# A change to a kernel

A Trainium2 kernel in Tile for eight cores. Each change is traced through the code before it is run; then its result is given, and at the end why.

## The inputs

From the reference program:

~~~python
kernel_name = 'mk_perceiver_d1_seqx_r8_d2a0ea'
~~~

The reference program's inputs, by name, type and shape, before any split over the cores:

~~~text
x: bfloat16 [128, 32, 128]
ctx_768: bfloat16 [128, 257, 96]
L0_xattn_Wq: bfloat16 [128, 1024]
L0_xattn_Wk: bfloat16 [96, 1024]
L0_xattn_Wv: bfloat16 [96, 1024]
L0_xattn_Wo: bfloat16 [1024, 128]
L0_xattn_bo: bfloat16 [128]
L0_attn_mix_k: bfloat16 [1, 1, 128]
L0_attn_mix_v: bfloat16 [1, 1, 128]
L0_attn_mix_r: bfloat16 [1, 1, 128]
L0_attn_W_key: bfloat16 [128, 128]
L0_attn_W_value: bfloat16 [128, 128]
L0_attn_W_receptance: bfloat16 [128, 128]
L0_attn_W_output: bfloat16 [128, 128]
L0_attn_time_decay: bfloat16 [16]
L0_attn_time_first: bfloat16 [16]
L0_ffn_Wr: bfloat16 [8, 128]
L0_ffn_br: bfloat16 [8]
L0_ffn_W1: bfloat16 [8, 512, 128]
L0_ffn_b1: bfloat16 [8, 512]
L0_ffn_W2: bfloat16 [8, 128, 512]
L0_ffn_b2: bfloat16 [8, 128]
~~~

## The kernel

This version passes the check below.

~~~python
from concourse import mybir
from concourse.masks import make_identity
dt = mybir.dt
F = mybir.ActivationFunctionType
A = mybir.AluOpType
AX = mybir.AxisListType
BF, FP = dt.bfloat16, dt.float32
G = 2
NB = 8
SLOW = False
def input_shard_spec():
    ax = ("core_a", "core_b", "hbm")
    return {"x": (ax, None, None), "ctx_768": (ax, None, None)}
class K:
    pass
def load(tc, nc, ins, cp):
    k = K()
    V, S, T, P, D = nc.vector, nc.scalar, nc.tensor, nc.gpsimd, nc.sync
    def c(shape, d, name):
        return cp.tile(shape, d, name=name)
    k.c = c
    k.x = c([128, G, 2, 128], BF, "x_in")
    S.dma_start(out=k.x[:].rearrange("p a i c -> p a (i c)"),
                in_=ins["x"][:, :, :].flatten().rearrange("(a p ic) -> p a ic", a=G, p=128))
    k.wkT = c([128, 8, 96], BF, "wkT")
    k.wqT = c([128, 8, 128], BF, "wqT")
    k.wvT = c([128, 8, 96], BF, "wvT")
    D.dma_start_transpose(k.wkT[:], ins["L0_xattn_Wk"][:, :])
    D.dma_start_transpose(k.wqT[:], ins["L0_xattn_Wq"][:, :])
    k.ctx = c([128, 16, 2, 96], BF, "ctx_nat")
    k.clb = c([128, 16, 96], BF, "clb")
    S.dma_start(out=k.clb[:], in_=ins["ctx_768"][:, 256, :].partition_broadcast(128))
    for lo, hi in ((0, 4), (4, 16)):
        S.dma_start(out=k.ctx[:, lo:hi].rearrange("p b j e -> p b (j e)"),
                    in_=ins["ctx_768"][lo:hi, 0:256, :].rearrange("b (p j) e -> p b (j e)", j=2))
    S.preload_act_table_set("natural_log_exp_and_others")
    k.wo = c([128, 8, 128], BF, "wo")
    P.dma_start(out=k.wo[:], in_=ins["L0_xattn_Wo"][:, :].rearrange("(j p) c -> p j c", p=128))
    k.bo_b = c([128, 128], BF, "bo_b")
    P.dma_start(out=k.bo_b[:], in_=ins["L0_xattn_bo"][:].partition_broadcast(128))
    k.rwn = c([128, 4, 128], BF, "rwn")
    for n, w in enumerate(("W_key", "W_value", "W_receptance", "W_output")):
        P.dma_start(out=k.rwn[:, n, :], in_=ins["L0_attn_" + w][:, :])
    k.sm = c([48, 128], BF, "sm")
    for n, w in enumerate(("mix_k", "mix_v", "mix_r")):
        P.dma_start(out=k.sm[n:n + 1, :], in_=ins["L0_attn_" + w][0, :, :])
    P.dma_start(out=k.sm[3:35, :], in_=ins["L0_ffn_b1"][:, :].rearrange("e (c f) -> (e c) f", f=128))
    k.td = c([1, 2, 16], BF, "td")
    P.dma_start(out=k.td[:, 0, :], in_=ins["L0_attn_time_decay"][:].unsqueeze(0))
    P.dma_start(out=k.td[:, 1, :], in_=ins["L0_attn_time_first"][:].unsqueeze(0))
    k.wr = c([8, 129], BF, "wr")
    P.dma_start(out=k.wr[:, 0:128], in_=ins["L0_ffn_Wr"][:, :])
    P.dma_start(out=k.wr[:, 128:129], in_=ins["L0_ffn_br"][:].unsqueeze(1))
    k.b2 = c([8, 128], BF, "b2")
    P.dma_start(out=k.b2[:], in_=ins["L0_ffn_b2"][:, :])
    k.w1n = c([128, 32, 128], BF, "w1n")
    for q in range(4):
        D.dma_start(out=k.w1n[:, 8 * q:8 * q + 8, :],
                    in_=ins["L0_ffn_W1"][2 * q:2 * q + 2, :, :].rearrange("e (c f) d -> f (e c) d", f=128))
    return k
def setup(nc, k, ps):
    c = k.c
    V, S, T, P, D = nc.vector, nc.scalar, nc.tensor, nc.gpsimd, nc.sync
    wz = c([128, 512], BF, "wz")
    V.memset(wz[:], 0.0)
    warm = ps.tile([128, 512], FP, name="warm", tag="S", bufs=2)
    for _ in range(12):
        T.matmul(warm[:], lhsT=wz[:, 0:128], rhs=wz[:], start=True, stop=True)
    k.ident = c([128, 128], BF, "ident")
    make_identity(nc, k.ident[:])
    k.identf = c([128, 128], FP, "identf")
    P.tensor_copy(k.identf[:], k.ident[:])
    k.eps = c([128, 1], FP, "eps")
    V.memset(k.eps[:], 1e-5)
    k.ctxA = c([128, 16, 2, 128], BF, "ctxA")
    V.memset(k.ctxA[:, :, :, 96:128], 0.0)
    V.memset(k.ctxA[:, :, :, 96:97], 1.0)
    k.ctxT = c([128, 16, 2, 128], BF, "ctxT")
    k.M = c([128, 16, 128], BF, "M")
    V.memset(k.M[:, :, 96:128], 0.0)
    k.os = [c([128, 2, 4, 128], BF, f"os{n}") for n in range(3)]
    k.VO = c([128, 16, 128], BF, "VO")
    k.xn3 = [c([128, 2, 128], FP, f"xn3_{g}") for g in range(G)]
    k.x2T = [c([128, NB, 33], BF, f"x2T{g}") for g in range(G)]
    k.ekp = [c([128, NB, 33], FP, f"ekp{g}") for g in range(G)]
    k.ebp = [c([128, NB, 33], FP, f"ebp{g}") for g in range(G)]
def ctx_prep(nc, k, lo, hi):
    nc.gpsimd.tensor_tensor(k.ctxA[:, lo:hi, :, 0:96], k.ctx[:, lo:hi],
                            k.clb[:, lo:hi].unsqueeze(2).to_broadcast([128, hi - lo, 2, 96]), A.subtract)
    nc.sync.dma_start_transpose(k.ctxT[:, lo:hi].rearrange("e b j p -> e (b j) p"),
                                k.ctxA[:, lo:hi].rearrange("p b j e -> p (b j e)"))
def fold_q(nc, k, ps):
    for j in range(4):
        pm = ps.tile([128, 4, 96], FP, name="pm", tag="psO", bufs=2)
        for q in range(4):
            h = 2 * (4 * (j // 2) + q) + j % 2
            r0 = 64 * (h % 2)
            nc.tensor.matmul(pm[:, q, :], lhsT=k.wqT[r0:r0 + 64, h // 2, :], rhs=k.wkT[r0:r0 + 64, h // 2, :],
                             start=True, stop=True)
        dst = k.M[:, :, 0:96].rearrange("p (a q t) e -> p a t q e", a=2, t=2)[:, j // 2, j % 2]
        if j % 2:
            nc.scalar.activation(dst, pm[:], F.Copy, scale=0.125)
        else:
            nc.vector.tensor_scalar(dst, pm[:], 0.125, None, A.mult)
def fold_v(nc, k, ins, ps):
    nc.gpsimd.memset(k.VO[96:128], 0.0)
    nc.sync.dma_start_transpose(k.wvT[:], ins["L0_xattn_Wv"][:, :])
    for j in range(4):
        pm = ps.tile([96, 4, 128], FP, name="pvo", tag="mm", bufs=2)
        for q in range(4):
            h = 2 * (4 * (j // 2) + q) + j % 2
            r0 = 64 * (h % 2)
            nc.tensor.matmul(pm[:, q, :], lhsT=k.wvT[r0:r0 + 64, h // 2, :], rhs=k.wo[r0:r0 + 64, h // 2, :],
                             start=True, stop=True)
        dst = k.VO[0:96].rearrange("p (a q t) e -> p a t q e", a=2, t=2)[:, j // 2, j % 2]
        if j % 2:
            nc.scalar.activation(dst, pm[:], F.Copy)
        else:
            nc.vector.tensor_copy(dst, pm[:])
def os_pads(nc, k):
    for t in k.os:
        nc.gpsimd.memset(t[:, :, :, 96:128], 0.0)
def prep_rwkv(nc, k, ps):
    c = k.c
    V, S, T, P, D = nc.vector, nc.scalar, nc.tensor, nc.gpsimd, nc.sync
    k.xbo = c([128, G, 2, 128], FP, "xbo")
    P.tensor_tensor(k.xbo[:].rearrange("p a i c -> p (a i) c"), k.x[:].rearrange("p a i c -> p (a i) c"),
                    k.bo_b[:].unsqueeze(1).to_broadcast([128, 2 * G, 128]), A.add)
    rwT = c([128, 4, 128], BF, "rwT")
    D.dma_start_transpose(rwT[:], k.rwn[:].rearrange("o n c -> o (n c)"))
    k.woT = rwT[:, 3, :]
    smT = ps.tile([128, 48], BF, name="smT", tag="mm", bufs=2)
    T.transpose(smT[:, 0:35], k.sm[0:35, :], k.ident[0:35, 0:35])
    cols = c([128, 35], FP, "cols")
    V.tensor_copy(cols[:], smT[:, 0:35])
    k.b1c = cols[:, 3:35]
    om = c([128, 3], FP, "om")
    V.tensor_scalar(om[:], cols[:, 0:3], -1.0, 1.0, A.mult, A.add)
    k.wA = c([128, 3, 128], BF, "wA")
    k.wB = c([128, 3, 128], BF, "wB")
    for n in range(3):
        V.tensor_scalar(k.wA[:, n, :], rwT[:, n, :], cols[:, n:n + 1], None, A.mult)
        V.tensor_scalar(k.wB[:, n, :], rwT[:, n, :], om[:, n:n + 1], None, A.mult)
    tdr = c([1, 2, 16, 8], BF, "tdr")
    V.tensor_copy(tdr[:], k.td[:].unsqueeze(3).to_broadcast([1, 2, 16, 8]))
    one = c([1, 1], BF, "one")
    V.memset(one[:], 1.0)
    ptd = ps.tile([128, 2], FP, name="ptd", tag="mm", bufs=2)
    for n in range(2):
        T.matmul(ptd[:, n:n + 1], lhsT=tdr[:, n, :, :].rearrange("o h e -> o (h e)"), rhs=one[:],
                 start=True, stop=True)
    eu = c([128, 4], FP, "eu")
    S.activation(eu[:, 0:2], ptd[:], F.Exp)
    S.activation(eu[:, 2:3], eu[:, 0:1], F.Exp, scale=-1.0)
    k.wc = c([128, 3], FP, "wc")
    V.tensor_scalar(k.wc[:, 0:1], eu[:, 2:3], 1e-7, None, A.max)
    V.tensor_tensor(k.wc[:, 1:2], k.wc[:, 0:1], eu[:, 1:2], A.mult)
    V.tensor_scalar(k.wc[:, 2:3], k.wc[:, 0:1], 1e-6, None, A.mult)
    tio = c([128, 33], FP, "tio")
    P.iota(tio[:], [[1, 33]], base=0, channel_multiplier=0, allow_small_or_imprecise_dtypes=True)
    dec = c([128, 33], FP, "dec")
    V.tensor_scalar(dec[:], tio[:], eu[:, 0:1], 87.3, A.mult, A.is_le)
    V.tensor_scalar(dec[:], dec[:], k.wc[:, 0:1], None, A.mult)
    V.memset(dec[:, 0:1], 0.0)
    V.memset(dec[:, 32:33], 0.0)
    k.dec = c([128, NB, 33], FP, "dec8")
    P.tensor_copy(k.dec[:], dec[:].unsqueeze(1).to_broadcast([128, NB, 33]))
    k.blk = c([128, 128], BF, "blk")
    P.memset(k.blk[:], 1.0)
    bv = k.blk[:].rearrange("p (h e) -> p h e", e=8)
    P.affine_select(out=bv, in_=bv, pattern=[[-8, 16], [0, 8]], compare_op=A.is_ge, fill=0.0, base=0,
                    channel_multiplier=1)
    P.affine_select(out=bv, in_=bv, pattern=[[8, 16], [0, 8]], compare_op=A.is_ge, fill=0.0, base=7,
                    channel_multiplier=-1)
    for g in range(G):
        for t in (k.x2T[g], k.ekp[g], k.ebp[g]):
            P.memset(t[:, :, 0:1], 0.0)
def prep_ffn(nc, k, ins, ps):
    c = k.c
    V, S, T, P, D = nc.vector, nc.scalar, nc.tensor, nc.gpsimd, nc.sync
    k.w1T = c([128, 32, 128], BF, "w1T")
    k.w2T = c([128, 4, 1024], BF, "w2T")
    for q in range(4):
        D.dma_start_transpose(k.w2T[:, :, 256 * q:256 * q + 256],
                              ins["L0_ffn_W2"][2 * q:2 * q + 2, :, :].rearrange("e d f -> (e d) f"))
    w1m = c([128, 32, 128], BF, "w1m")
    for q in range(4):
        sl = slice(8 * q, 8 * q + 8)
        P.tensor_tensor(w1m[:, sl, 1:128], k.w1n[:, sl, 1:128],
                        k.w1n[:, sl, 0:1].to_broadcast([128, 8, 127]), A.subtract)
        P.tensor_copy(w1m[:, sl, 0], k.b1c[:, sl])
        D.dma_start_transpose(k.w1T[:, sl, :], w1m[:, sl, :].rearrange("f n d -> f (n d)"))
    wrm = c([8, 128], FP, "wrm")
    V.tensor_tensor(wrm[:], k.wr[:, 0:128], k.wr[:, 0:1].to_broadcast([8, 128]), A.subtract)
    V.tensor_copy(wrm[:, 0:1], k.wr[:, 128:129])
    pw = ps.tile([128, 8], FP, name="pw", tag="mm", bufs=2)
    T.transpose(pw[:], wrm[:], k.identf[0:8, 0:8])
    k.wrT = c([128, 8], FP, "wrT")
    V.tensor_copy(k.wrT[:], pw[:])
    k.rank = c([128, 8], FP, "rk")
    P.iota(k.rank[:], [[-1, 8]], base=8, channel_multiplier=0, allow_small_or_imprecise_dtypes=True)
    for g in range(G):
        P.memset(k.xn3[g][:, :, 0:1], 1.0)
def layernorm(nc, k, wp, src, dst, n, c0=0):
    V, S = nc.vector, nc.scalar
    st = wp.tile([128, n, 6], FP, name="st")
    mv = wp.tile([128, n, 2], FP, name="mv")
    for i in range(n):
        V.bn_stats(st[:, i, :], src[:, i, :])
        V.bn_aggr(mv[:, i, :], st[:, i, :])
    rs = wp.tile([128, n, 2], FP, name="rs")
    S.activation(rs[:, :, 0], mv[:, :, 1], F.Ln, bias=k.eps[:])
    S.activation(rs[:, :, 1], rs[:, :, 0], F.Exp, scale=-0.5)
    for i in range(n):
        V.tensor_scalar(dst[:, i, c0:], src[:, i, c0:], mv[:, i, 0:1], rs[:, i, 1:2], A.subtract, A.mult)
def qproj(nc, k, g, wp, ps):
    V, S, T, P = nc.vector, nc.scalar, nc.tensor, nc.gpsimd
    xn = wp.tile([128, 2, 128], BF, name="xn")
    layernorm(nc, k, wp, k.x[:, g], xn, 2)
    pt = ps.tile([128, 2, 128], BF, name="pt", tag="mm", bufs=2)
    for i in range(2):
        T.transpose(pt[:, i, :], xn[:, i, :], k.ident[:])
    xnT = wp.tile([128, 256], BF, name="xnT")
    V.tensor_copy(xnT[:], pt[:].rearrange("p i n -> p (i n)"))
    if g == 0:
        fold_q(nc, k, ps)
    q = wp.tile([128, 16, 2, 128], BF, name="q")
    for h2 in range(8):
        pq = ps.tile([128, 2, 256], FP, name="pq", tag="psO", bufs=2)
        for u in range(2):
            T.matmul(pq[:, u, :], lhsT=k.M[:, 2 * h2 + u, :], rhs=xnT[:], start=True, stop=True)
        dst = q[:, 2 * h2:2 * h2 + 2].rearrange("e h i p -> e h (i p)")
        if h2 % 2 == 0:
            S.activation(dst, pq[:], F.Copy)
        else:
            V.tensor_copy(dst, pq[:])
    return q
def attn(nc, k, g, wp, ps, slow, flags, q, hooks):
    V, S, T, P = nc.vector, nc.scalar, nc.tensor, nc.gpsimd
    OT = wp.tile([128, NB, 512], BF, name="OT")
    for bl in range(NB):
        b = g * NB + bl
        if bl in hooks:
            hooks[bl]()
        cs = slice(16 * bl, 16 * bl + 16)
        sT = ps.tile([128, 2, 512], FP, name="sT", tag="S", bufs=2)
        if slow:
            nm = wp.tile([128, 4], FP, name="nm")
            nmb = wp.tile([128, 4], BF, name="nmb")
            qb = wp.tile([128, 16, 2, 16], BF, name="qb")
            V.tensor_copy(qb[:], q[:, :, :, cs])
            qf = qb[:].rearrange("e h i p -> e (h i p)")
            for t in range(4):
                sn = ps.tile([128, 256], FP, name="sn", tag="mm", bufs=2)
                T.matmul(sn[:], lhsT=qf[:, 128 * t:128 * t + 128],
                         rhs=k.ctxT[:, b].rearrange("e j p -> e (j p)"), start=True, stop=True)
                V.tensor_reduce(nm[:, t:t + 1], sn[:], AX.X, A.max)
            V.tensor_scalar(nmb[:], nm[:], 0.0, -1.0, A.max, A.mult)
        for j in range(2):
            T.matmul(sT[:, j, :], lhsT=k.ctxT[:, b, j, :], rhs=q[:, :, :, cs], start=True, stop=not slow)
            if slow:
                for t in range(4):
                    T.matmul(sT[:, j, 128 * t:128 * t + 128], lhsT=nmb[:, t:t + 1].to_broadcast([128, 128]),
                             rhs=k.ident[:], start=False, stop=(t == 3))
        pT = wp.tile([128, 2, 512], BF, name="pT")
        if slow:
            S.activation(pT[:], sT[:], F.Exp)
        else:
            S.activation(pT[:], sT[:], F.Exp, accum_out=flags[:, b:b + 1])
        o = ps.tile([128, 4, 97], FP, name="o", tag="psO", bufs=2)
        for t in range(4):
            for j in range(2):
                T.matmul(o[:, t, :], lhsT=pT[:, j, 128 * t:128 * t + 128], rhs=k.ctxA[:, b, j, 0:97],
                         start=(t == 0 and j == 0), stop=(j == 1), skip_group_check=True)
        r = wp.tile([128, 4], FP, name="r")
        if slow:
            last = wp.tile([128, 4], FP, name="last")
            S.activation(last[:], nmb[:], F.Exp)
            V.tensor_tensor(r[:], o[:, :, 96], last[:], A.add)
        else:
            V.tensor_scalar(r[:], o[:, :, 96], 1.0, None, A.add)
        V.reciprocal(r[:], r[:])
        os = k.os[(b // 2) % 3]
        for t in range(4):
            V.scalar_tensor_tensor(os[:, bl % 2, t, 0:96], o[:, t, 0:96], r[:, t:t + 1], k.clb[:, b, :],
                                   A.mult, A.add)
        if bl % 2:
            nc.sync.dma_start_transpose(OT[:, bl - 1:bl + 1, :].rearrange("e b (t n) -> e (b t) n", t=4),
                                        os[:].rearrange("n b t e -> n (b t e)"))
    yT = ps.tile([128, 2, 128], FP, name="yT", tag="mm", bufs=2)
    OTv = OT[:].rearrange("e b (h i p) -> e h i b p", h=16, i=2)
    for h in range(16):
        T.matmul(yT[:].rearrange("c i (b p) -> c i b p", b=NB), lhsT=k.VO[:, h, :], rhs=OTv[:, h],
                 start=(h == 0), stop=(h == 15))
    yS = wp.tile([128, 2, 128], FP, name="yS")
    S.activation(yS[:], yT[:], F.Copy)
    y = ps.tile([128, 2, 128], FP, name="y", tag="mm", bufs=2)
    for i in range(2):
        T.transpose(y[:, i, :], yS[:, i, :], k.identf[:])
    x1 = wp.tile([128, 2, 128], FP, name="x1")
    V.tensor_tensor(x1[:], y[:], k.xbo[:, g], A.add)
    return x1
def rwkv(nc, k, g, wp, ps, x1):
    V, S, T, P = nc.vector, nc.scalar, nc.tensor, nc.gpsimd
    xn = wp.tile([128, 2, 128], BF, name="xn2")
    layernorm(nc, k, wp, x1, xn, 2)
    pt = ps.tile([128, 2, 128], BF, name="pt2", tag="mm", bufs=2)
    for i in range(2):
        T.transpose(pt[:, i, :], xn[:, i, :], k.ident[:])
    x2T, ekp, ebp = k.x2T[g], k.ekp[g], k.ebp[g]
    for i in range(2):
        V.tensor_copy(x2T[:, :, 1:33].rearrange("c b (p i) -> c b p i", i=2)[:, :, :, i],
                      pt[:, i, :].rearrange("c (b p) -> c b p", p=16))
    cur, prev = x2T[:, :, 1:33], x2T[:, :, 0:32]
    kv = ps.tile([128, 2, 256], FP, name="kv", tag="psO", bufs=2)
    pr = ps.tile([128, 256], FP, name="pr", tag="mm", bufs=2)
    for n, o in ((0, kv[:, 0, :]), (1, kv[:, 1, :]), (2, pr[:])):
        T.matmul(o, lhsT=k.wA[:, n, :], rhs=cur, start=True, stop=False)
        T.matmul(o, lhsT=k.wB[:, n, :], rhs=prev, start=False, stop=True)
    ek = wp.tile([128, 256], BF, name="ek")
    S.activation(ek[:], kv[:, 0, :], F.Exp)
    eb = ps.tile([128, 256], FP, name="eb", tag="mm", bufs=2)
    T.matmul(eb[:], lhsT=k.blk[:], rhs=ek[:], start=True, stop=True)
    V.tensor_tensor(ekp[:, :, 1:33], kv[:, 1, :].rearrange("c (b t) -> c b t", b=NB),
                    ek[:].rearrange("c (b t) -> c b t", b=NB), A.mult)
    S.activation(ebp[:, :, 1:33], eb[:].rearrange("c (b t) -> c b t", b=NB), F.Copy)
    rc = wp.tile([128, 256], FP, name="rc")
    V.tensor_scalar(rc[:], pr[:], -43.0, None, A.max)
    S.activation(rc[:], rc[:], F.Exp, scale=-1.0)
    S.activation(rc[:], rc[:], F.Ln, bias=1.0)
    S.activation(rc[:], rc[:], F.Exp, scale=-1.0)
    za = wp.tile([128, NB, 33], FP, name="za")
    zb = wp.tile([128, NB, 33], FP, name="zb")
    fl = lambda t: t[:].rearrange("c b t -> c (b t)")
    V.tensor_tensor_scan(fl(zb), fl(ebp), fl(k.dec), 0.0, A.add, A.mult)
    V.tensor_tensor_scan(fl(za), fl(ekp), fl(k.dec), 0.0, A.add, A.mult)
    v3 = lambda t: t[:].rearrange("c (b t) -> c b t", b=NB)
    den = wp.tile([128, 256], FP, name="den")
    num = wp.tile([128, 256], FP, name="num")
    V.scalar_tensor_tensor(v3(den), ebp[:, :, 1:33], k.wc[:, 1:2], zb[:, :, 0:32], A.mult, A.add)
    V.tensor_scalar(den[:], den[:], k.wc[:, 2:3], 2.0 ** -20, A.max, A.mult)
    S.activation(den[:], den[:], F.Ln)
    S.activation(den[:], den[:], F.Exp, scale=-1.0)
    V.scalar_tensor_tensor(v3(num), ekp[:, :, 1:33], k.wc[:, 1:2], za[:, :, 0:32], A.mult, A.add)
    V.scalar_tensor_tensor(num[:], num[:], 2.0 ** -20, rc[:], A.mult, A.mult)
    rw = wp.tile([128, 2, 128], BF, name="rw")
    V.tensor_tensor(rw[:], num[:].rearrange("c (q i) -> c i q", i=2), den[:].rearrange("c (q i) -> c i q", i=2),
                    A.mult)
    po = ps.tile([128, 2, 128], FP, name="po2", tag="mm", bufs=2)
    for i in range(2):
        T.matmul(po[:, i, :], lhsT=rw[:, i, :], rhs=k.woT, start=True, stop=True)
    x2 = wp.tile([128, 2, 128], FP, name="x2")
    V.tensor_tensor(x2[:], po[:], x1[:], A.add)
    return x2
def ffn(nc, k, g, wp, ps, x2, outb):
    V, S, T, P = nc.vector, nc.scalar, nc.tensor, nc.gpsimd
    xn = k.xn3[g]
    layernorm(nc, k, wp, x2, xn, 2, c0=1)
    pt = ps.tile([128, 2, 128], FP, name="pt3", tag="mm", bufs=2)
    for i in range(2):
        T.transpose(pt[:, i, :], xn[:, i, :], k.identf[:])
    xb = wp.tile([128, 256], BF, name="xb")
    V.tensor_copy(xb[:], pt[:].rearrange("p i n -> p (i n)"))
    xf = wp.tile([128, 2, 128], FP, name="xf")
    S.activation(xf[:], pt[:], F.Copy)
    pl = ps.tile([128, 2, 8], FP, name="plg", tag="mm", bufs=2)
    for i in range(2):
        T.matmul(pl[:, i, :], lhsT=xf[:, i, :], rhs=k.wrT[:], start=True, stop=True)
    mx = wp.tile([128, 2], FP, name="mx")
    lg = wp.tile([128, 2, 8], FP, name="lg")
    V.tensor_reduce(mx[:], pl[:], AX.X, A.max)
    V.tensor_tensor(lg[:], pl[:], mx[:].unsqueeze(2).to_broadcast([128, 2, 8]), A.is_equal)
    V.tensor_tensor(lg[:], lg[:], k.rank[:].unsqueeze(1).to_broadcast([128, 2, 8]), A.mult)
    mx2 = wp.tile([128, 2], FP, name="mx2")
    V.tensor_reduce(mx2[:], lg[:], AX.X, A.max)
    oh = wp.tile([128, 2, 8], FP, name="oh")
    ohb = wp.tile([128, 2, 8], BF, name="ohb")
    V.tensor_tensor(oh[:], lg[:], mx2[:].unsqueeze(2).to_broadcast([128, 2, 8]), A.is_equal)
    V.tensor_copy(ohb[:], oh[:])
    poh = ps.tile([8, 256], BF, name="poh", tag="mm", bufs=2)
    for i in range(2):
        T.transpose(poh[:, 128 * i:128 * i + 128], ohb[:, i, :], k.ident[:])
    ohT = wp.tile([8, 256], BF, name="ohT")
    V.tensor_copy(ohT[:], poh[:])
    pb = ps.tile([128, 2, 128], FP, name="pb", tag="mm", bufs=2)
    for i in range(2):
        T.matmul(pb[:, i, :], lhsT=ohT[:, 128 * i:128 * i + 128], rhs=k.b2[:], start=True, stop=True)
    acc = wp.tile([128, 2, 128], FP, name="acc")
    V.tensor_tensor(acc[:], pb[:], x2[:], A.add)
    for e in range(8):
        hp = ps.tile([128, 4, 256], FP, name="hp", tag="S", bufs=2)
        hs = wp.tile([128, 4, 256], BF, name="hs")
        for q in range(4):
            T.matmul(hp[:, q, :], lhsT=k.w1T[:, 4 * e + q, :], rhs=xb[:], start=True, stop=True)
        if e in (1, 4, 6):
            V.tensor_scalar(hs[:], hp[:], 0.0, None, A.max)
        else:
            S.activation(hs[:], hp[:], F.Relu)
        y = ps.tile([128, 2, 128], FP, name="yf", tag="psO", bufs=2)
        for i in range(2):
            for q in range(4):
                T.matmul(y[:, i, :], lhsT=hs[:, q, 128 * i:128 * i + 128], rhs=k.w2T[:, q, 128 * e:128 * e + 128],
                         start=(q == 0), stop=(q == 3))
        for i in range(2):
            V.scalar_tensor_tensor(outb[:, g, i, :] if e == 7 else acc[:, i, :], y[:, i, :], oh[:, i, e:e + 1],
                                   acc[:, i, :], A.mult, A.add)
def kernel(tc, ins, outs):
    nc = tc.nc
    out = outs[0]
    with tc.sbuf_pool(name="cst", bufs=1) as cp, tc.sbuf_pool(name="wrk", bufs=2) as wp, \
            tc.psum_pool(name="ps", bufs=1) as ps:
        outb = cp.tile([128, G, 2, 128], BF, name="outb")
        every = [cp.tile([128, 8, 256], BF, name=f"every{g}") for g in range(G)]
        flags = cp.tile([128, 16], FP, name="flags")
        k = load(tc, nc, ins, cp)
        setup(nc, k, ps)
        ctx_prep(nc, k, 0, 2)
        q0 = qproj(nc, k, 0, wp, ps)
        ctx_prep(nc, k, 2, 4)
        os_pads(nc, k)
        def h0():
            ctx_prep(nc, k, 4, 8)
        def h2():
            ctx_prep(nc, k, 8, 12)
            fold_v(nc, k, ins, ps)
        def h4():
            prep_rwkv(nc, k, ps)
            ctx_prep(nc, k, 12, 16)
        x1 = [None] * G
        x2 = [None] * G
        x1[0] = attn(nc, k, 0, wp, ps, SLOW, flags, q0, {0: h0, 2: h2, 4: h4})
        q1 = qproj(nc, k, 1, wp, ps)
        x2[0] = rwkv(nc, k, 0, wp, ps, x1[0])
        x1[1] = attn(nc, k, 1, wp, ps, SLOW, flags, q1, {0: lambda: prep_ffn(nc, k, ins, ps)})
        x2[1] = rwkv(nc, k, 1, wp, ps, x1[1])
        for g in range(G):
            ffn(nc, k, g, wp, ps, x2[g], outb)
        with tc.collective(replica_groups=[list(range(8))], shared_outs=[e[:] for e in every], sems=G) as cc:
            for g in range(G):
                cc.remote_dma_broadcast_einops(every[g][:], outb[:, g].rearrange("p i c -> p (i c)"),
                                               remote_sem=cc.sems[g], repeat="R p f -> S p R f")
            for g in range(G):
                cc.wait_inc(cc.sems[g], 16, acquire=[every[g][:]])
        of = out[:, :, :].flatten().rearrange("(r a p ic) -> a p r ic", r=8, a=G, p=128)
        for g in range(G):
            nc.sync.dma_start(out=of[g], in_=every[g][:])
~~~

## The check

Each version is built for the chip and then run in the instruction-level simulator with its race detector on. The run must end, and the outputs must be finite and agree with the reference within bounds. A version can fail by a data race, a semaphore race, a deadlock, NaN or inf, wrong values, a read of memory that it has not written, or a refusal by the build. The simulator fills memory that was never written with NaN and refuses most reads of bytes that still belong to an earlier tile. Tile gives a tile its slot at its first write; tiles of one tag take their slots in the order in which the code first writes them, while other ready work may be reordered; a deadlock over slots is found when the kernel is built.

## Change 1, to the kernel above

~~~diff
--- before.py
+++ after.py
@@ -7,6 +7,7 @@
 BF, FP = dt.bfloat16, dt.float32
 G = 2
 NB = 8
+RAW = 4
 SLOW = False
 def input_shard_spec():
     ax = ("core_a", "core_b", "hbm")
@@ -20,51 +21,63 @@
         return cp.tile(shape, d, name=name)
     k.c = c
     k.x = c([128, G, 2, 128], BF, "x_in")
-    S.dma_start(out=k.x[:].rearrange("p a i c -> p a (i c)"),
-                in_=ins["x"][:, :, :].flatten().rearrange("(a p ic) -> p a ic", a=G, p=128))
     k.wkT = c([128, 8, 96], BF, "wkT")
     k.wqT = c([128, 8, 128], BF, "wqT")
     k.wvT = c([128, 8, 96], BF, "wvT")
+    k.ctxA = c([128, 16, 2, 128], BF, "ctxA")
+    k.ctx = c([128, 16, 2, 96], BF, "ctx")
     D.dma_start_transpose(k.wkT[:], ins["L0_xattn_Wk"][:, :])
+    S.dma_start(out=k.x[:].rearrange("p a i c -> p a (i c)"),
+                in_=ins["x"][:, :, :].flatten().rearrange("(a p ic) -> p a ic", a=G, p=128))
     D.dma_start_transpose(k.wqT[:], ins["L0_xattn_Wq"][:, :])
-    k.ctx = c([128, 16, 2, 96], BF, "ctx_nat")
+    def ctx_load(eng, lo, hi):
+        eng.dma_start(out=k.ctx[:, lo:hi].rearrange("p b j e -> p b (j e)"),
+                      in_=ins["ctx_768"][lo:hi, 0:256, :].rearrange("b (p j) e -> p b (j e)", j=2))
+    k.cl = c([16, 96], BF, "cl")
+    S.dma_start(out=k.cl[:], in_=ins["ctx_768"][:, 256, :])
+    for j in range(2):
+        S.dma_start(out=k.ctxA[:, 0:RAW, j, 0:96],
+                    in_=ins["ctx_768"][0:RAW, 0:256, :].rearrange("b (p j) e -> p b j e", j=2)[:, :, j])
+    k.clr = c([1, 16, 97], BF, "clr")
+    S.dma_start(out=k.clr[:, :, 0:96], in_=ins["ctx_768"][:, 256, :].unsqueeze(0))
     k.clb = c([128, 16, 96], BF, "clb")
-    S.dma_start(out=k.clb[:], in_=ins["ctx_768"][:, 256, :].partition_broadcast(128))
-    for lo, hi in ((0, 4), (4, 16)):
-        S.dma_start(out=k.ctx[:, lo:hi].rearrange("p b j e -> p b (j e)"),
-                    in_=ins["ctx_768"][lo:hi, 0:256, :].rearrange("b (p j) e -> p b (j e)", j=2))
+    S.dma_start(out=k.clb[:, RAW:], in_=ins["ctx_768"][RAW:, 256, :].partition_broadcast(128))
+    ctx_load(S, RAW, 8)
+    ctx_load(D, 8, 16)
     S.preload_act_table_set("natural_log_exp_and_others")
     k.wo = c([128, 8, 128], BF, "wo")
+    k.bo_b = c([128, 128], BF, "bo_b")
+    k.rwn = c([128, 4, 128], BF, "rwn")
+    k.sm = c([48, 128], BF, "sm")
+    k.td = c([1, 2, 16], BF, "td")
+    k.wr = c([8, 129], BF, "wr")
+    k.b2 = c([8, 128], BF, "b2")
+    k.w1n = c([128, 32, 128], BF, "w1n")
+    return k
+def load_rest(nc, k, ins):
+    P = nc.gpsimd
     P.dma_start(out=k.wo[:], in_=ins["L0_xattn_Wo"][:, :].rearrange("(j p) c -> p j c", p=128))
-    k.bo_b = c([128, 128], BF, "bo_b")
     P.dma_start(out=k.bo_b[:], in_=ins["L0_xattn_bo"][:].partition_broadcast(128))
-    k.rwn = c([128, 4, 128], BF, "rwn")
     for n, w in enumerate(("W_key", "W_value", "W_receptance", "W_output")):
         P.dma_start(out=k.rwn[:, n, :], in_=ins["L0_attn_" + w][:, :])
-    k.sm = c([48, 128], BF, "sm")
     for n, w in enumerate(("mix_k", "mix_v", "mix_r")):
         P.dma_start(out=k.sm[n:n + 1, :], in_=ins["L0_attn_" + w][0, :, :])
     P.dma_start(out=k.sm[3:35, :], in_=ins["L0_ffn_b1"][:, :].rearrange("e (c f) -> (e c) f", f=128))
-    k.td = c([1, 2, 16], BF, "td")
     P.dma_start(out=k.td[:, 0, :], in_=ins["L0_attn_time_decay"][:].unsqueeze(0))
     P.dma_start(out=k.td[:, 1, :], in_=ins["L0_attn_time_first"][:].unsqueeze(0))
-    k.wr = c([8, 129], BF, "wr")
+    for q in range(4):
+        P.dma_start(out=k.w1n[:, 8 * q:8 * q + 8, :],
+                    in_=ins["L0_ffn_W1"][2 * q:2 * q + 2, :, :].rearrange("e (c f) d -> f (e c) d", f=128))
     P.dma_start(out=k.wr[:, 0:128], in_=ins["L0_ffn_Wr"][:, :])
     P.dma_start(out=k.wr[:, 128:129], in_=ins["L0_ffn_br"][:].unsqueeze(1))
-    k.b2 = c([8, 128], BF, "b2")
     P.dma_start(out=k.b2[:], in_=ins["L0_ffn_b2"][:, :])
-    k.w1n = c([128, 32, 128], BF, "w1n")
-    for q in range(4):
-        D.dma_start(out=k.w1n[:, 8 * q:8 * q + 8, :],
-                    in_=ins["L0_ffn_W1"][2 * q:2 * q + 2, :, :].rearrange("e (c f) d -> f (e c) d", f=128))
-    return k
 def setup(nc, k, ps):
     c = k.c
     V, S, T, P, D = nc.vector, nc.scalar, nc.tensor, nc.gpsimd, nc.sync
     wz = c([128, 512], BF, "wz")
     V.memset(wz[:], 0.0)
     warm = ps.tile([128, 512], FP, name="warm", tag="S", bufs=2)
-    for _ in range(12):
+    for _ in range(16):
         T.matmul(warm[:], lhsT=wz[:, 0:128], rhs=wz[:], start=True, stop=True)
     k.ident = c([128, 128], BF, "ident")
     make_identity(nc, k.ident[:])
@@ -72,9 +85,11 @@
     P.tensor_copy(k.identf[:], k.ident[:])
     k.eps = c([128, 1], FP, "eps")
     V.memset(k.eps[:], 1e-5)
-    k.ctxA = c([128, 16, 2, 128], BF, "ctxA")
-    V.memset(k.ctxA[:, :, :, 96:128], 0.0)
-    V.memset(k.ctxA[:, :, :, 96:97], 1.0)
+    P.memset(k.ctxA[:, :, :, 97:128], 0.0)
+    P.memset(k.ctxA[:, :, :, 96:97], 1.0)
+    V.memset(k.clr[:, :, 96:97], 1.0)
+    k.ones = c([1, 128], BF, "ones")
+    V.memset(k.ones[:], 1.0)
     k.ctxT = c([128, 16, 2, 128], BF, "ctxT")
     k.M = c([128, 16, 128], BF, "M")
     V.memset(k.M[:, :, 96:128], 0.0)
@@ -84,6 +99,23 @@
     k.x2T = [c([128, NB, 33], BF, f"x2T{g}") for g in range(G)]
     k.ekp = [c([128, NB, 33], FP, f"ekp{g}") for g in range(G)]
     k.ebp = [c([128, NB, 33], FP, f"ebp{g}") for g in range(G)]
+def cl_prep(nc, k, ps):
+    k.clT = k.c([128, 16], FP, "clT")
+    k.clZ = k.c([128, 16], BF, "clZ")
+    nc.vector.memset(k.clT[:], 0.0)
+    nc.vector.memset(k.clZ[:], 0.0)
+    pc = ps.tile([96, 16], BF, name="pc", tag="mm", bufs=2)
+    nc.tensor.transpose(pc[:], k.cl[:], k.ident[0:16, 0:16])
+    nc.vector.tensor_copy(k.clT[0:96, :], pc[:])
+    nc.vector.tensor_copy(k.clZ[0:96, RAW:], pc[:, RAW:])
+def ctx_raw(nc, k, ps, lo, hi):
+    for lo in range(lo, hi, 2):
+        pt = ps.tile([128, 2, 2, 128], BF, name="pct", tag="mm", bufs=2)
+        for b in range(2):
+            for j in range(2):
+                nc.tensor.transpose(pt[:, b, j, :], k.ctxA[:, lo + b, j, :], k.ident[:])
+        for b in range(2):
+            nc.vector.tensor_scalar(k.ctxT[:, lo + b], pt[:, b], k.clT[:, lo + b:lo + b + 1], None, A.subtract)
 def ctx_prep(nc, k, lo, hi):
     nc.gpsimd.tensor_tensor(k.ctxA[:, lo:hi, :, 0:96], k.ctx[:, lo:hi],
                             k.clb[:, lo:hi].unsqueeze(2).to_broadcast([128, hi - lo, 2, 96]), A.subtract)
@@ -117,6 +149,13 @@
             nc.scalar.activation(dst, pm[:], F.Copy)
         else:
             nc.vector.tensor_copy(dst, pm[:])
+def fold_vs(nc, k, ps):
+    k.VOs = k.c([128, 128], BF, "VOs")
+    nc.gpsimd.memset(k.VOs[96:128, :], 0.0)
+    pm = ps.tile([96, 128], FP, name="pvs", tag="mm", bufs=2)
+    for j in range(8):
+        nc.tensor.matmul(pm[:], lhsT=k.wvT[:, j, :], rhs=k.wo[:, j, :], start=(j == 0), stop=(j == 7))
+    nc.vector.tensor_copy(k.VOs[0:96, :], pm[:])
 def os_pads(nc, k):
     for t in k.os:
         nc.gpsimd.memset(t[:, :, :, 96:128], 0.0)
@@ -181,6 +220,7 @@
     k.w1T = c([128, 32, 128], BF, "w1T")
     k.w2T = c([128, 4, 1024], BF, "w2T")
     for q in range(4):
+        V.tensor_copy(k.w2T[0:1, 0, 256 * q:256 * q + 1], k.r[0:1, 4 + q, 0:1])
         D.dma_start_transpose(k.w2T[:, :, 256 * q:256 * q + 256],
                               ins["L0_ffn_W2"][2 * q:2 * q + 2, :, :].rearrange("e d f -> (e d) f"))
     w1m = c([128, 32, 128], BF, "w1m")
@@ -235,13 +275,14 @@
         else:
             V.tensor_copy(dst, pq[:])
     return q
-def attn(nc, k, g, wp, ps, slow, flags, q, hooks):
+def attn(nc, k, g, wp, ps, slow, q, hooks):
     V, S, T, P = nc.vector, nc.scalar, nc.tensor, nc.gpsimd
     OT = wp.tile([128, NB, 512], BF, name="OT")
     for bl in range(NB):
         b = g * NB + bl
         if bl in hooks:
             hooks[bl]()
+        raw = b < RAW
         cs = slice(16 * bl, 16 * bl + 16)
         sT = ps.tile([128, 2, 512], FP, name="sT", tag="S", bufs=2)
         if slow:
@@ -263,35 +304,56 @@
                     T.matmul(sT[:, j, 128 * t:128 * t + 128], lhsT=nmb[:, t:t + 1].to_broadcast([128, 128]),
                              rhs=k.ident[:], start=False, stop=(t == 3))
         pT = wp.tile([128, 2, 512], BF, name="pT")
+        S.activation(pT[:], sT[:], F.Exp)
+        o = ps.tile([128, 4, 97], FP, name="o", tag="psO", bufs=2)
         if slow:
-            S.activation(pT[:], sT[:], F.Exp)
-        else:
-            S.activation(pT[:], sT[:], F.Exp, accum_out=flags[:, b:b + 1])
-        o = ps.tile([128, 4, 97], FP, name="o", tag="psO", bufs=2)
+            el = ps.tile([1, 4, 128], FP, name="el", tag="mm", bufs=2)
+            for t in range(4):
+                T.matmul(el[:, t, :], lhsT=nmb[:, t:t + 1], rhs=k.ident[:], start=True, stop=True)
+            er = wp.tile([1, 4, 128], BF, name="er")
+            S.activation(er[:], el[:], F.Exp)
+            last = wp.tile([128, 4], FP, name="last")
+            S.activation(last[:], nmb[:], F.Exp)
+        if raw:
+            if slow:
+                for t in range(4):
+                    T.matmul(o[:, t, :], lhsT=er[:, t, :], rhs=k.clr[:, b, :], start=(t == 0), stop=False,
+                             skip_group_check=True)
+            else:
+                T.matmul(o[:], lhsT=k.ones[:], rhs=k.clr[:, b, :].unsqueeze(1).to_broadcast([1, 4, 97]),
+                         start=True, stop=False, skip_group_check=True)
         for t in range(4):
             for j in range(2):
                 T.matmul(o[:, t, :], lhsT=pT[:, j, 128 * t:128 * t + 128], rhs=k.ctxA[:, b, j, 0:97],
-                         start=(t == 0 and j == 0), stop=(j == 1), skip_group_check=True)
-        r = wp.tile([128, 4], FP, name="r")
-        if slow:
-            last = wp.tile([128, 4], FP, name="last")
-            S.activation(last[:], nmb[:], F.Exp)
-            V.tensor_tensor(r[:], o[:, :, 96], last[:], A.add)
+                         start=(not raw and t == 0 and j == 0), stop=(j == 1), skip_group_check=True)
+        r = k.r[:, b, :]
+        if raw:
+            V.reciprocal(r, o[:, :, 96])
         else:
-            V.tensor_scalar(r[:], o[:, :, 96], 1.0, None, A.add)
-        V.reciprocal(r[:], r[:])
+            if slow:
+                V.tensor_tensor(r, o[:, :, 96], last[:], A.add)
+            else:
+                V.tensor_scalar(r, o[:, :, 96], 1.0, None, A.add)
+            V.reciprocal(r, r)
+        late = bl >= NB - 2
         os = k.os[(b // 2) % 3]
-        for t in range(4):
-            V.scalar_tensor_tensor(os[:, bl % 2, t, 0:96], o[:, t, 0:96], r[:, t:t + 1], k.clb[:, b, :],
-                                   A.mult, A.add)
-        if bl % 2:
+        V.tensor_tensor(os[:, bl % 2, :, 0:96], o[:, :, 0:96], r.unsqueeze(2).to_broadcast([128, 4, 96]), A.mult)
+        if late:
+            pz = ps.tile([128, 4, 128], BF, name="pz", tag="mm", bufs=2)
+            for t in range(4):
+                T.transpose(pz[:, t, :], os[:, bl % 2, t, :], k.ident[:])
+            V.tensor_copy(OT[:, bl, :], pz[:].rearrange("e t n -> e (t n)"))
+        elif bl % 2:
             nc.sync.dma_start_transpose(OT[:, bl - 1:bl + 1, :].rearrange("e b (t n) -> e (b t) n", t=4),
                                         os[:].rearrange("n b t e -> n (b t e)"))
     yT = ps.tile([128, 2, 128], FP, name="yT", tag="mm", bufs=2)
     OTv = OT[:].rearrange("e b (h i p) -> e h i b p", h=16, i=2)
     for h in range(16):
         T.matmul(yT[:].rearrange("c i (b p) -> c i b p", b=NB), lhsT=k.VO[:, h, :], rhs=OTv[:, h],
-                 start=(h == 0), stop=(h == 15))
+                 start=(h == 0), stop=False)
+    T.matmul(yT[:].rearrange("c i (b p) -> c i b p", b=NB), lhsT=k.VOs[:],
+             rhs=k.clZ[:, g * NB:g * NB + NB].unsqueeze(1).unsqueeze(3).to_broadcast([128, 2, NB, 16]),
+             start=False, stop=True)
     yS = wp.tile([128, 2, 128], FP, name="yS")
     S.activation(yS[:], yT[:], F.Copy)
     y = ps.tile([128, 2, 128], FP, name="y", tag="mm", bufs=2)
@@ -411,27 +473,31 @@
             tc.psum_pool(name="ps", bufs=1) as ps:
         outb = cp.tile([128, G, 2, 128], BF, name="outb")
         every = [cp.tile([128, 8, 256], BF, name=f"every{g}") for g in range(G)]
-        flags = cp.tile([128, 16], FP, name="flags")
         k = load(tc, nc, ins, cp)
+        k.r = cp.tile([128, 16, 4], FP, name="r_all")
         setup(nc, k, ps)
-        ctx_prep(nc, k, 0, 2)
+        cl_prep(nc, k, ps)
         q0 = qproj(nc, k, 0, wp, ps)
-        ctx_prep(nc, k, 2, 4)
+        ctx_raw(nc, k, ps, 0, RAW)
+        ctx_prep(nc, k, 4, 6)
+        ctx_prep(nc, k, 6, 8)
         os_pads(nc, k)
+        load_rest(nc, k, ins)
         def h0():
-            ctx_prep(nc, k, 4, 8)
+            pass
         def h2():
             ctx_prep(nc, k, 8, 12)
             fold_v(nc, k, ins, ps)
+            fold_vs(nc, k, ps)
         def h4():
             prep_rwkv(nc, k, ps)
             ctx_prep(nc, k, 12, 16)
         x1 = [None] * G
         x2 = [None] * G
-        x1[0] = attn(nc, k, 0, wp, ps, SLOW, flags, q0, {0: h0, 2: h2, 4: h4})
+        x1[0] = attn(nc, k, 0, wp, ps, SLOW, q0, {0: h0, 2: h2, 4: h4})
         q1 = qproj(nc, k, 1, wp, ps)
         x2[0] = rwkv(nc, k, 0, wp, ps, x1[0])
-        x1[1] = attn(nc, k, 1, wp, ps, SLOW, flags, q1, {0: lambda: prep_ffn(nc, k, ins, ps)})
+        x1[1] = attn(nc, k, 1, wp, ps, SLOW, q1, {0: lambda: prep_ffn(nc, k, ins, ps)})
         x2[1] = rwkv(nc, k, 1, wp, ps, x1[1])
         for g in range(G):
             ffn(nc, k, g, wp, ps, x2[g], outb)
~~~

### Trace

1. Hunks in order.
 - `RAW = 4` is added.
 - `load`: `ctxA` and `ctx` are allocated here. New `cl` [16,96] and `clr` [1,16,97]. `ctxA[:, 0:4, j, 0:96]` is loaded directly, `clb` and `ctx` only from batch 4.
 - `load_rest`: the gpsimd loads move here, with W1 now on the gpsimd queue.
 - `setup`: 16 warm matmuls. The `ctxA` column fills move to gpsimd, and `clr` column 96 and `ones` are filled.
 - New `cl_prep` (`pc`, tag mm), `ctx_raw` (`pct`, tag mm) and `fold_vs` (`pvs`, tag mm).
 - `prep_ffn`: a one-element copy into `w2T` before each transpose.
 - `attn`: no `flags`; raw seeding of `o`; `k.r`; one `tensor_tensor` instead of four; PE transposes `pz` (tag mm) for the last two batches; a 17th matmul into `yT`.
 - `kernel`: new call order.

2. Does every `ctxA` byte have a writer before `ctx_raw` transposes it? Batches 0..3 get columns 0:96 from two scalar-queue DMAs, j=0 and j=1. The source `"b (p j) e -> p b j e"` indexed at j is [128,4,96], equal to the destination. `P.memset(k.ctxA[:, :, :, 97:128], 0.0)` and the 96:97 fill cover the rest for all 16 batches. Batches 4..15 get 0:96 from `ctx_prep`. All is written earlier in code, and Tile adds the semaphores.

3. Is an unloaded part of `ctx` or `clb` read? `ctx_load(S, 4, 8)` and `ctx_load(D, 8, 16)` fill 4..15; `clb[:, RAW:]` likewise. The `ctx_prep` calls are (4,6), (6,8), (8,12), (12,16). The old read `k.clb[:, b, :]` in `attn` is deleted. Batches 0..3 of both tiles have no reader.

4. `cl_prep`: `pc` [96,16] bf16 is the transpose of `cl` [16,96] with a 16x16 identity; dtypes agree. `clT` and `clZ` are zeroed in full, then rows 0:96 overwritten, `clZ` only in columns 4..15. Everything is defined.

5. `ctx_raw(0, 4)` makes two trips, lo=0 and lo=2. Each `pct` is 2*2*128*2 = 1024 bytes, within one bank. Four 128x128 transposes each write an even unit-step run from a 4-byte boundary, the form the Trainium skill's PSUM page says lands at its own addresses; the bank-wide bit clear does no harm since nothing accumulates. `tensor_scalar` subtracts fp32 `clT[:, b:b+1]`, giving (ctx - cl) transposed. Row 96 holds 1 - 0 = 1, as on the other path, and meets `M` rows 96:128, which are zero. The score of the 257th token stays zero.

6. Does the raw seed accumulate correctly? For b=0, the K=1 matmul writes all 4*97 = 388 columns (1552 bytes, one bank) with `start=True`. The next eight have `start=(not raw and ...)`, False. By the Trainium skill's PSUM page the first clears the bank's bits and sets those of its columns, so the eight add. Column 96 gets 1 from `clr` plus the sum of p; columns 0:96 get cl plus sum p*ctx. That is numerator and denominator with the last token included, so `V.reciprocal(r, o[:, :, 96])` needs no +1. For b=4 and b=15, `start` is True at t=0, j=0: the bits of the bank clear, later t overwrite first, and the +1 is kept.

7. Could the K=1 and K=128 matmuls count as different row tiles colliding in one bank? The K=1 operands start at partition 0, and the following 128-row matmul uses row group 0 as well, so the two share array rows. The skill's TensorE page has matmuls complete in program order. No separate row tile is formed.

8. `clr` bytes: columns 0:96 by DMA, 96 by `V.memset(k.clr[:, :, 96:97], 1.0)`. Row starts are 194*b bytes, multiples of 2, legal for bf16.

9. Non-raw batches lose the added cl: is it restored? `VOs` sums `wvT[:, j, :]`ᵀ times `wo[:, j, :]` over j=0..7, that is over all 1024 rows, or the sum of the 16 `VO` heads. The last `yT` matmul adds `VOs`ᵀ·`clZ`, broadcast from [128,8] to [128,2,8,16], matching "c i b p". For g=0, columns 0..3 are zero, where cl is already in the average; 4..7 carry cl. For g=1, all eight carry it. Rows 96:128 of `VOs` and `clZ` are zero. `start=False, stop=True` continues the group opened at h=0. Rounding changes place but not order of size.

10. `wo` is loaded in `load_rest`, called before `attn`; `fold_v` in hook 2 writes `wvT` before `fold_vs` reads it. `VOs` exists before the g=0 `yT`. `w1n`, `wr`, `b2`, `sm`, `td`, `rwn` and `bo_b` are all loaded before `prep_rwkv` and `prep_ffn`.

11. Late path, bl=6 and 7: `os` index is 0 for b=6,7 and 1 for b=14,15, with pads zeroed by `os_pads`. `pz[e, t, n]` equals `os[n, bl, t, e]`; `OT[e, bl, t*128+n]` is the layout the DMA gives. The DMA branch runs at bl=1, 3, 5, so all eight `OT` rows are written. Reuse of `os` 0 at b=6 against the transpose issued at b=1 is a tracked write after read.

12. `tensor_tensor` into `os` has one PSUM input (`o`) and one SBUF input, `r` broadcast to [128,4,96]. This is legal for VectorE.

13. `prep_ffn` copies `k.r[0:1, 4+q, 0:1]`, q=0..3, so batches 4..7, written by the g=0 attention, called earlier. The element of `w2T` at partition 0, column 256q lies inside the transpose's destination and is overwritten; Tile orders the two writes. It only delays the DMA.

14. Slots: S takes 2 tiles of 4 KiB, four banks; psO two; mm two. New mm tiles are at most 2 KiB. `pc`, `pct`, `pvs` and `pz` each have their readers straight after, before a third mm tile is needed, and none holds a slot across another's first write in a cycle. With `SLOW = False`, `el` is never made. SBUF growth is about 4 KiB against a rough total near 175 KiB, well under the usable 208.

15. The riskiest new access is the seeded accumulation into `o`; it closes on `start=(not raw and t == 0 and j == 0)` after a full-width `start=True` matmul. The moved cl term closes on `clZ` being zero for columns below `RAW`. No fault was found; the forecast is a pass.

Verdict before the run: it passes the check (chance of passing: 88 in 100).

### Result

The version passed the check.

## Why change 1 passed

A near version read memory that it had not written, or went out of bounds:

~~~text
concourse.bass_interp.WorkerFailure: Worker process crashed during simulation: 1 (exit code 1), 2 (exit code 1), 3 (exit code 1), 4 (exit code 1), 5 (exit code 1), 6 (exit code 1), 7 (exit code 1), 8 (exit code 1)
Worker 1 raised RuntimeError: Attempt to read data for sbuf tensor r_all_134 (id: 26) accessed memory that's uninitialized
(The other workers' errors are in this exception's `raised`, and on stderr.)
~~~

From that version to this one:

~~~diff
--- before.py
+++ after.py
@@ -221,5 +221,5 @@
     k.w2T = c([128, 4, 1024], BF, "w2T")
     for q in range(4):
-        V.tensor_copy(k.w2T[0:1, 0, 256 * q:256 * q + 1], k.r[0:1, 8 + q, 0:1])
+        V.tensor_copy(k.w2T[0:1, 0, 256 * q:256 * q + 1], k.r[0:1, 4 + q, 0:1])
         D.dma_start_transpose(k.w2T[:, :, 256 * q:256 * q + 256],
                               ins["L0_ffn_W2"][2 * q:2 * q + 2, :, :].rearrange("e d f -> (e d) f"))
~~~

The weakest new read is the one-element copy in `prep_ffn`, `k.r[0:1, 4 + q, 0:1]`. Nothing fills `r_all` beforehand: `k.r = cp.tile([128, 16, 4], FP, name="r_all")` is followed by no memset, and slice `b` is written only in `attn`, through `r = k.r[:, b, :]`.

`prep_ffn` is hook 0 of the second `attn` call. It is traced at `bl` = 0, `b` = 8, and `hooks[bl]()` stands above the writes of that trip. Slices 0 to 7 then have earlier writers in the code, from the first `attn` call; slices 8 to 15 have none. With `4 + q` the copies read slices 4 to 7, so Tile makes each read wait for its reciprocal.

With `8 + q` they read slices 8 to 11, whose writers come later in the code. Such a read is ordered ahead of those writes, not behind them. The message names `r_all_134` as uninitialized, and the index is the only difference between the versions. Worker 1's error does not say which `q`; q = 0, slice 8, is likely.

The rule, that such a copy's read of unwritten bytes is refused, comes from the message; which slices are written comes from the code. The value copied does not matter, since the transpose after it overwrites the element.

The trace in hindsight. Step 13 decided it: it gave the read as batches 4 to 7 and their writer as the first attention call, which is what the near version lacks. Step 15 ranked the seeded `o` higher. Recounted, 4*97 = 388 columns is 1552 bytes, and eight matmuls follow the seed. The simulator pass settles that sum and the restored term of step 9 within the check's bounds; on a chip they are not run. Step 5 has one slip: `V.memset(k.M[:, :, 96:128], 0.0)` zeroes columns of `M`, not rows, so row 96 of `ctxT` meets row 96 of `q`, which those columns make zero; its conclusion holds.

To carry over. When an added instruction reads a slice of a persistent tile only to delay later work, check that the slice's writer comes before the read in traced code order, counting the trip on which a hook is called.
